# First full version: fused recommender forward pass (embedding lookups, factorization machine, three-layer MLP, softmax) in raw Bass with hand-placed semaphores and split float32r matmuls

A Trainium2 kernel in raw Bass, reviewed for correctness before it was run.

## The reference

~~~python
import numpy as np
import jax
import jax.numpy as jnp
def _softmax(x, axis=-1):
    return jax.nn.softmax(x, axis=axis)
def _gelu(x):
    return jax.nn.gelu(x, approximate=True)
def _silu(x):
    return jax.nn.silu(x)
def _sigmoid(x):
    return jax.nn.sigmoid(x)
def _layernorm(x, axis=-1, eps=1e-05):
    m = jnp.mean(x, axis=axis, keepdims=True)
    v = jnp.var(x, axis=axis, keepdims=True)
    return (x - m) / jnp.sqrt(v + eps)
def _scatter_add(tgt, idx, src, axis=0):
    return tgt.at[idx].add(src)
def _segment_sum(src, seg, n):
    return jax.ops.segment_sum(src, seg, n)
kernel_name = 'mk_rec_standalone_d1_rec_r8_88d6e7'
def setup_inputs(seed: int=0):
    np.random.seed(seed)
    _w = jnp.asarray
    def _rec_inputs():
        import jax
        import jax.numpy as jnp
        _rk = jax.random.key(seed)
        r_visual = 0.000121155 + 1.00018 * jax.random.normal(jax.random.fold_in(_rk, 1), (2048, 256), jnp.float32)
        r_user_id = jax.random.randint(jax.random.fold_in(_rk, 2), (2048,), 79, 999919, jnp.int32)
        r_hour = jax.random.randint(jax.random.fold_in(_rk, 3), (2048,), 0, 24, jnp.int32)
        r_scale = jax.random.uniform(jax.random.fold_in(_rk, 4), (2048, 1), jnp.float32, 0.0, 0.999884)
        r_gender = jax.random.randint(jax.random.fold_in(_rk, 5), (2048,), 0, 2, jnp.int32)
        r_age = jax.random.randint(jax.random.fold_in(_rk, 6), (2048,), 0, 8, jnp.int32)
        r_attribute = jax.random.randint(jax.random.fold_in(_rk, 7), (2048,), 0, 40, jnp.int32)
        return (r_visual, r_user_id, r_hour, r_scale, r_gender, r_age, r_attribute)
    r_visual, r_user_id, r_hour, r_scale, r_gender, r_age, r_attribute = _rec_inputs()
    def _L0_rec_setup():
        import jax, jax.numpy as jnp
        import numpy as np
        NUM_USERS = 125000
        NUM_AGES = 8
        NUM_ATTR = 40
        FACE_K = 64
        VISUAL_DIM = 256
        HIDDEN = 512
        BATCH = 2048
        VOCAB = NUM_USERS + 24 + 2 + NUM_AGES + NUM_ATTR
        key = jax.random.key(seed)
        ks = jax.random.split(key, 24)
        s = 0.02
        inp = {'user_id': jax.random.randint(ks[0], (BATCH,), 0, NUM_USERS), 'hour': jax.random.randint(ks[1], (BATCH,), 0, 24), 'visual': jax.random.normal(ks[2], (BATCH, VISUAL_DIM), jnp.float32), 'scale': jax.random.uniform(ks[3], (BATCH, 1), jnp.float32), 'gender': jax.random.randint(ks[4], (BATCH,), 0, 2), 'age': jax.random.randint(ks[5], (BATCH,), 0, NUM_AGES), 'attribute': jax.random.randint(ks[6], (BATCH,), 0, NUM_ATTR), 'user_emb': jax.random.normal(ks[7], (NUM_USERS, FACE_K), jnp.float32) * s, 'hour_emb': jax.random.normal(ks[8], (24, FACE_K), jnp.float32) * s, 'gender_emb': jax.random.normal(ks[9], (2, FACE_K), jnp.float32) * s, 'age_emb': jax.random.normal(ks[10], (NUM_AGES, FACE_K), jnp.float32) * s, 'attr_emb': jax.random.normal(ks[11], (NUM_ATTR, FACE_K), jnp.float32) * s, 'visu_w': jax.random.normal(ks[12], (FACE_K, VISUAL_DIM), jnp.float32) * s, 'visu_b': jnp.zeros((FACE_K,), jnp.float32), 'fm_w': jax.random.normal(ks[13], (2, VOCAB), jnp.float32) * s, 'fm_b': jnp.zeros((2,), jnp.float32), 'w1': jax.random.normal(ks[14], (HIDDEN, 6 * FACE_K), jnp.float32) * s, 'b1': jnp.zeros((HIDDEN,), jnp.float32), 'w2': jax.random.normal(ks[15], (HIDDEN, HIDDEN), jnp.float32) * s, 'b2': jnp.zeros((HIDDEN,), jnp.float32), 'w3': jax.random.normal(ks[16], (2, HIDDEN), jnp.float32) * s, 'b3': jnp.zeros((2,), jnp.float32)}
        return inp
    _L0_rec_all = _L0_rec_setup()
    _L0_rec_in = {k: v for k, v in _L0_rec_all.items() if k in ('user_emb', 'hour_emb', 'gender_emb', 'age_emb', 'attr_emb', 'visu_w', 'visu_b', 'fm_w', 'fm_b', 'w1', 'b1', 'w2', 'b2', 'w3', 'b3')}
    del _L0_rec_all
    return {'r_visual': r_visual, 'r_user_id': r_user_id, 'r_hour': r_hour, 'r_scale': r_scale, 'r_gender': r_gender, 'r_age': r_age, 'r_attribute': r_attribute, 'L0_rec_user_emb': _L0_rec_in['user_emb'], 'L0_rec_hour_emb': _L0_rec_in['hour_emb'], 'L0_rec_gender_emb': _L0_rec_in['gender_emb'], 'L0_rec_age_emb': _L0_rec_in['age_emb'], 'L0_rec_attr_emb': _L0_rec_in['attr_emb'], 'L0_rec_visu_w': _L0_rec_in['visu_w'], 'L0_rec_visu_b': _L0_rec_in['visu_b'], 'L0_rec_fm_w': _L0_rec_in['fm_w'], 'L0_rec_fm_b': _L0_rec_in['fm_b'], 'L0_rec_w1': _L0_rec_in['w1'], 'L0_rec_b1': _L0_rec_in['b1'], 'L0_rec_w2': _L0_rec_in['w2'], 'L0_rec_b2': _L0_rec_in['b2'], 'L0_rec_w3': _L0_rec_in['w3'], 'L0_rec_b3': _L0_rec_in['b3']}
def reference(r_visual, r_user_id, r_hour, r_scale, r_gender, r_age, r_attribute, L0_rec_user_emb, L0_rec_hour_emb, L0_rec_gender_emb, L0_rec_age_emb, L0_rec_attr_emb, L0_rec_visu_w, L0_rec_visu_b, L0_rec_fm_w, L0_rec_fm_b, L0_rec_w1, L0_rec_b1, L0_rec_w2, L0_rec_b2, L0_rec_w3, L0_rec_b3):
    import jax
    import jax.numpy as jnp
    def _L0_rec_ref(user_id, hour, visual, scale, gender, age, attribute, user_emb, hour_emb, gender_emb, age_emb, attr_emb, visu_w, visu_b, fm_w, fm_b, w1, b1, w2, b2, w3, b3):
        import jax, jax.numpy as jnp
        import numpy as np
        NUM_USERS = 125000
        NUM_AGES = 8
        NUM_ATTR = 40
        FACE_K = 64
        VISUAL_DIM = 256
        HIDDEN = 512
        BATCH = 2048
        VOCAB = NUM_USERS + 24 + 2 + NUM_AGES + NUM_ATTR
        B = user_id.shape[0]
        cols = jnp.stack([user_id, NUM_USERS + hour, NUM_USERS + 24 + gender, NUM_USERS + 24 + 2 + age, NUM_USERS + 24 + 2 + NUM_AGES + attribute], axis=1)
        linear_part = fm_w[:, cols].sum(axis=2).T + fm_b
        user = user_emb[user_id]
        hr = hour_emb[hour]
        face = jnp.stack([gender_emb[gender], attr_emb[attribute], age_emb[age]], axis=1)
        face = scale[:, None, :] * jnp.tanh(face)
        embeddings = jnp.concatenate([user[:, None, :], hr[:, None, :], face], axis=1)
        so = jnp.square(embeddings.sum(axis=1)) - jnp.square(embeddings).sum(axis=1)
        second_order = 0.5 * so.sum(axis=1)
        fm = linear_part + second_order[:, None]
        vis = visual @ visu_w.T + visu_b
        x = jnp.concatenate([embeddings.reshape(B, 5 * FACE_K), vis], axis=1)
        x = jax.nn.relu(x @ w1.T + b1)
        x = jax.nn.relu(x @ w2.T + b2)
        x = x @ w3.T + b3
        return jax.nn.softmax(fm + x, axis=1)
    y = _L0_rec_ref(r_user_id, r_hour, r_visual, r_scale, r_gender, r_age, r_attribute, L0_rec_user_emb, L0_rec_hour_emb, L0_rec_gender_emb, L0_rec_age_emb, L0_rec_attr_emb, L0_rec_visu_w, L0_rec_visu_b, L0_rec_fm_w, L0_rec_fm_b, L0_rec_w1, L0_rec_b1, L0_rec_w2, L0_rec_b2, L0_rec_w3, L0_rec_b3)
    return y
_drawn_inputs = setup_inputs
def setup_inputs(seed=0):
    import zlib
    import numpy as np
    out = dict(_drawn_inputs(seed))
    spreads = {'L0_rec_visu_b': (0.0, 0.8),
     'L0_rec_fm_b': (0.0, 0.662),
     'L0_rec_b1': (0.0, 0.8),
     'L0_rec_b2': (0.0, 2.0),
     'L0_rec_b3': (0.0, 0.697)}
    factors = {'r_visual': 8.0,
     'r_scale': 8.0,
     'L0_rec_user_emb': 24.539,
     'L0_rec_hour_emb': 25.325,
     'L0_rec_gender_emb': 8.0,
     'L0_rec_age_emb': 8.0,
     'L0_rec_attr_emb': 8.0,
     'L0_rec_visu_w': 8.0,
     'L0_rec_w1': 8.0,
     'L0_rec_w2': 8.0,
     'L0_rec_fm_w': 8.0}
    for name, (base, spread) in spreads.items():
        noise = np.random.default_rng([zlib.crc32(name.encode()), seed]).standard_normal(out[name].shape)
        drawn = base * np.exp(spread * noise) if base else spread * noise
        out[name] = jnp.asarray(drawn.astype(out[name].dtype))
    for name, factor in factors.items():
        out[name] = (out[name] * factor).astype(out[name].dtype)
    return out
~~~

## The kernel

A first version; none has passed the check yet.

The kernel runs the whole model on one core in eight groups of 256 rows, with each engine's program pipelined against the others through counting semaphores and two-slot buffers. The small-field embedding tables are folded into the first layer, so one-hot matrices replace those gathers, and user rows come by indirect DMA. Layers 1 and 2 and the factorization-machine lookups use float32r matmuls on high and low parts to keep near-fp32 accuracy. The second-order term is built from sums and squared norms, and the last layer and softmax run on VectorE and ScalarE.

~~~python
import concourse.bass as bass
from concourse import mybir
from contextlib import ExitStack
P = 128
ROWS = 2048
GROUP = 256
TILES_PER_GROUP = GROUP // P
GROUPS = ROWS // GROUP
TILES = ROWS // P
EMB = 64
VIS = 256
HIDDEN = 512
KT = HIDDEN // P
FIELD_SIZES = (24, 2, 8, 40)
LOOKUP = sum(FIELD_SIZES)
BIAS_ROWS = 2
ROWS_A = LOOKUP + BIAS_ROWS
ROWS_B = LOOKUP - FIELD_SIZES[0]
ROWS_X = ROWS_A + ROWS_B
USERS = 125000
VOCAB = USERS + LOOKUP
FM_COLS = 2 * EMB + 4
def rec_program(nc, visual, user_ids, code_rows, scale_rows, scale_cols, user_emb, fm_user,
                hidden1_w, fold_w, fold_tables, bias_onehot, b1_row, lookup_rows, linear_rows,
                visu_w, visu_b, w2, b2_rows, w3, row_consts, identity, out):
    fp32 = mybir.dt.float32
    fp32r = mybir.dt.float32r
    i32 = mybir.dt.int32
    ALU = mybir.AluOpType
    ACT = mybir.ActivationFunctionType
    AX = mybir.AxisListType.X
    ctx = ExitStack()
    with ctx:
        def sb(name, shape, dt=fp32):
            return ctx.enter_context(nc.sbuf_tensor(name, shape, dt))
        def pb(name, shape, dt=fp32):
            return ctx.enter_context(nc.psum_tensor(name, shape, dt))
        def sem(name):
            return ctx.enter_context(nc.semaphore(name))
        def r(ap):
            return ap.bitcast(fp32r)
        ids = sb("ids", [P, TILES], i32)
        codes = sb("codes", [ROWS_X, ROWS], i32)
        scale_b = sb("scale_b", [ROWS_X, ROWS])
        scale_c = sb("scale_c", [P, TILES])
        vis_in = sb("vis_in", [P, 2, ROWS])
        consts = sb("consts", [P, 5])
        ident = sb("ident", [P, P])
        w1_raw = sb("w1_raw", [P, HIDDEN])
        fold_w_sb = sb("fold_w_sb", [P, 2, HIDDEN])
        fold_t = sb("fold_t", [P, 2, ROWS_X])
        bias_hot = sb("bias_hot", [1, ROWS_X])
        b1_sb = sb("b1_sb", [1, HIDDEN])
        tab = sb("tab", [ROWS_A, FM_COLS])
        visw = sb("visw", [P, 2, EMB])
        visb = sb("visb", [P, 1])
        w2_raw = sb("w2_raw", [P, KT, HIDDEN])
        b2_raw = sb("b2_raw", [2, HIDDEN])
        w3_b = sb("w3_b", [P, 2, HIDDEN])
        w1_hi = sb("w1_hi", [P, HIDDEN])
        w1_lo = sb("w1_lo", [P, HIDDEN])
        w2_hi = sb("w2_hi", [P, KT, HIDDEN])
        w2_lo = sb("w2_lo", [P, KT, HIDDEN])
        fold_hi = sb("fold_hi", [ROWS_X, HIDDEN])
        fold_lo = sb("fold_lo", [ROWS_X, HIDDEN])
        tab_hi = sb("tab_hi", [ROWS_A, FM_COLS])
        tab_lo = sb("tab_lo", [ROWS_A, FM_COLS])
        b2_hi = sb("b2_hi", [2, HIDDEN])
        b2_tmp = sb("b2_tmp", [2, HIDDEN])
        b2_split = sb("b2_split", [2, HIDDEN])
        ones2 = sb("ones2", [2, P])
        id_neg = sb("id_neg", [P, 2, TILES])
        id_wrap = sb("id_wrap", [P, 2, TILES])
        emb_idx = sb("emb_idx", [P, TILES], i32)
        fm_idx = sb("fm_idx", [P, TILES], i32)
        user_rows = sb("user_rows", [P, TILES, EMB])
        fm_rows = sb("fm_rows", [P, TILES, 2])
        user_pad = sb("user_pad", [P, 2, TILES_PER_GROUP, P])
        sc_hi = sb("sc_hi", [ROWS_X, 2, GROUP])
        sc_raw = sb("sc_raw", [ROWS_X, 2, GROUP])
        sc_part = sb("sc_part", [ROWS_X, 2, GROUP])
        hot_scaled = sb("hot_scaled", [ROWS_X, 2, GROUP])
        hot = sb("hot", [ROWS_A, 2, GROUP])
        xa_hi = sb("xa_hi", [P, 2, GROUP])
        xa_lo = sb("xa_lo", [P, 2, GROUP])
        h_hi = sb("h_hi", [P, 2, KT, GROUP])
        h_lo = sb("h_lo", [P, 2, KT, GROUP])
        face_scaled = sb("face_scaled", [P, 2, TILES_PER_GROUP, EMB])
        fm_sum = sb("fm_sum", [P, TILES, EMB])
        fm_small = sb("fm_small", [P, TILES, 4])
        fm_total = sb("fm_total", [P, TILES, EMB])
        fm_sq = sb("fm_sq", [P, TILES, EMB])
        user_sq = sb("user_sq", [P, TILES, EMB])
        sum_sq = sb("sum_sq", [P, TILES])
        user_norm = sb("user_norm", [P, TILES])
        scale2 = sb("scale2", [P, TILES])
        norms = sb("norms", [P, 4, TILES])
        base_lin = sb("base_lin", [P, TILES, 2])
        base = sb("base", [P, TILES, 2])
        dot_sink = sb("dot_sink", [P, 4, 2, HIDDEN])
        mlp = sb("mlp", [P, TILES, 2])
        logits = sb("logits", [P, TILES, 2])
        top = sb("top", [P, TILES])
        shifted = sb("shifted", [P, TILES, 2])
        expd = sb("expd", [P, TILES, 2])
        denom = sb("denom", [P, TILES])
        inv = sb("inv", [P, TILES])
        probs = sb("probs", [P, TILES, 2])
        ps_xa = pb("ps_xa", [P, 512])
        ps_h = [pb(f"ps_h{j}", [P, 2, GROUP]) for j in range(2)]
        ps_fm = pb("ps_fm", [P, 512])
        ps_l2 = [pb(f"ps_l2_{j}", [P, HIDDEN]) for j in range(4)]
        ids_in = sem("ids_in")
        first_in = sem("first_in")
        second_in = sem("second_in")
        rest_in = sem("rest_in")
        vis_first_in = sem("vis_first_in")
        vis_second_in = sem("vis_second_in")
        vis_rest_in = sem("vis_rest_in")
        consts_in = sem("consts_in")
        ident_in = sem("ident_in")
        visw_in = sem("visw_in")
        w1_in = sem("w1_in")
        fold_in = sem("fold_in")
        tab_in = sem("tab_in")
        w2_in = [sem(f"w2_in{k}") for k in range(2)]
        w3_in = sem("w3_in")
        b2_in = sem("b2_in")
        scale_c_in = sem("scale_c_in")
        user_in = [sem(f"user_in{p}") for p in range(2)]
        fm_rows_in = sem("fm_rows_in")
        out_done = sem("out_done")
        dve_step = sem("dve_step")
        act_step = sem("act_step")
        pool_step = sem("pool_step")
        pad_zeroed = sem("pad_zeroed")
        emb_idx_ready = sem("emb_idx_ready")
        fm_idx_ready = sem("fm_idx_ready")
        tables_tanh = sem("tables_tanh")
        fold_done = sem("fold_done")
        fold_hi_done = sem("fold_hi_done")
        fold_lo_done = sem("fold_lo_done")
        w1_hi_done = sem("w1_hi_done")
        w1_lo_done = sem("w1_lo_done")
        w2_hi_done = sem("w2_hi_done")
        w2_lo_done = sem("w2_lo_done")
        tab_hi_done = sem("tab_hi_done")
        tab_lo_done = sem("tab_lo_done")
        b2_parts_done = sem("b2_parts_done")
        b2_done = sem("b2_done")
        ones_done = sem("ones_done")
        pad_ready = sem("pad_ready")
        scale_parts = sem("scale_parts")
        scale_merged = sem("scale_merged")
        hots_ready = sem("hots_ready")
        xa_ready = sem("xa_ready")
        xa_hi_done = sem("xa_hi_done")
        xa_lo_done = sem("xa_lo_done")
        h_ready = sem("h_ready")
        h_hi_done = sem("h_hi_done")
        h_lo_done = sem("h_lo_done")
        fm_ready = sem("fm_ready")
        fm_face_done = sem("fm_face_done")
        fm_taken = sem("fm_taken")
        l2_ready = sem("l2_ready")
        l2_free = sem("l2_free")
        user_norm_done = sem("user_norm_done")
        sum_sq_done = sem("sum_sq_done")
        logits_shifted = sem("logits_shifted")
        exp_done = sem("exp_done")
        probs_done = sem("probs_done")
        LOOP_STEPS = GROUPS - 2
        def in_loop(eng, step):
            with eng.Fori(0, LOOP_STEPS // 2) as i:
                for parity in range(2):
                    step(i * 2 + parity, parity, True, True)
            step(GROUPS - 2, 0, True, False)
            step(GROUPS - 1, 1, False, False)
        def cols(g):
            return bass.ds(g * GROUP, GROUP)
        def tiles(g):
            return bass.ds(g * TILES_PER_GROUP, TILES_PER_GROUP)
        block = ctx.enter_context(nc.Block())
        @block.sync
        def _(sp):
            def rows(lo, hi, arrived):
                sp.dma_start(codes[:, lo:hi], code_rows[:, lo:hi]).then_inc(arrived, 16)
                sp.dma_start(scale_b[:, lo:hi], scale_rows[:, lo:hi]).then_inc(arrived, 16)
            sp.dma_start(ids[:], user_ids).then_inc(ids_in, 16)
            sp.dma_start(consts[:], row_consts).then_inc(consts_in, 16)
            rows(0, GROUP, first_in)
            sp.dma_start(ident[:], identity).then_inc(ident_in, 16)
            sp.dma_start(vis_in[:, :, 0:GROUP], visual[:, :, 0:GROUP]).then_inc(vis_first_in, 16)
            for k in range(2):
                sp.dma_start(w2_raw[:, 2 * k:2 * k + 2, :], w2[:, 2 * k:2 * k + 2, :]).then_inc(w2_in[k], 16)
            rows(GROUP, 2 * GROUP, second_in)
            sp.dma_start(vis_in[:, :, GROUP:2 * GROUP], visual[:, :, GROUP:2 * GROUP]).then_inc(vis_second_in, 16)
            sp.dma_start(w3_b[:], w3.rearrange("(a j) n -> a j n", a=1).to_broadcast([P, 2, HIDDEN])).then_inc(w3_in, 16)
            sp.dma_start(scale_c[:], scale_cols).then_inc(scale_c_in, 16)
            rows(2 * GROUP, ROWS, rest_in)
            sp.dma_start(vis_in[:, :, 2 * GROUP:ROWS], visual[:, :, 2 * GROUP:ROWS]).then_inc(vis_rest_in, 16)
            sp.wait_ge(probs_done, 1)
            sp.dma_start(out, probs[:]).then_inc(out_done, 16)
            sp.wait_ge(out_done, 16)
        @block.gpsimd
        def _(pool):
            nc.gpsimd.memset(user_pad[:], 0.0).then_inc(pad_zeroed, 1)
            pool.wait_ge(emb_idx_ready, 1)
            for t in range(TILES):
                g = t // TILES_PER_GROUP
                if t % TILES_PER_GROUP == 0 and g >= 2:
                    pool.wait_ge(user_in[g % 2], 16 * TILES_PER_GROUP * (g // 2))
                nc.gpsimd.indirect_dma_start(
                    out=user_rows[:, t, :], out_offset=None, in_=user_emb,
                    in_offset=bass.IndirectOffsetOnAxis(ap=emb_idx[:, t:t + 1], axis=0),
                ).then_inc(user_in[g % 2], 16)
            pool.wait_ge(fm_idx_ready, 1)
            for t in range(TILES):
                nc.gpsimd.indirect_dma_start(
                    out=fm_rows[:, t, :], out_offset=None, in_=fm_user,
                    in_offset=bass.IndirectOffsetOnAxis(ap=fm_idx[:, t:t + 1], axis=0),
                ).then_inc(fm_rows_in, 16)
            for p in range(2):
                pool.wait_ge(user_in[p], 16 * TILES // 2)
            nc.gpsimd.tensor_tensor(out=user_sq[:], in0=user_rows[:], in1=user_rows[:],
                                    op=ALU.mult).then_inc(user_norm_done, 1)
            half = TILES // 2
            for n in range(2):
                part = slice(n * half, (n + 1) * half)
                pool.wait_ge(fm_taken, (n + 1) * GROUPS // 2)
                nc.gpsimd.tensor_tensor(out=fm_total[:, part, :], in0=fm_sum[:, part, :],
                                        in1=user_rows[:, part, :], op=ALU.add).then_inc(pool_step, 1)
                pool.wait_ge(pool_step, n + 1)
                nc.gpsimd.tensor_tensor(out=fm_sq[:, part, :], in0=fm_total[:, part, :],
                                        in1=fm_total[:, part, :], op=ALU.mult).then_inc(sum_sq_done, 1)
        @block.scalar
        def _(act):
            act.dma_start(fold_t[:], fold_tables).then_inc(fold_in, 16)
            act.dma_start(fold_w_sb[:], fold_w).then_inc(fold_in, 16)
            act.dma_start(bias_hot[:], bias_onehot).then_inc(fold_in, 16)
            act.dma_start(b1_sb[:], b1_row).then_inc(fold_in, 16)
            act.dma_start(visw[:], visu_w).then_inc(visw_in, 16)
            act.dma_start(visb[:], visu_b).then_inc(visw_in, 16)
            act.dma_start(w1_raw[:], hidden1_w).then_inc(w1_in, 16)
            act.dma_start(tab[:, 0:2 * EMB], lookup_rows).then_inc(tab_in, 16)
            act.dma_start(tab[:, 2 * EMB:2 * EMB + 2], linear_rows).then_inc(tab_in, 16)
            act.dma_start(b2_raw[:], b2_rows).then_inc(b2_in, 16)
            def scale_split(g, parity):
                nc.scalar.activation(r(sc_hi[:, parity, :]), scale_b[:, cols(g)], ACT.Copy)
                nc.scalar.mul(sc_raw[:, parity, :], scale_b[:, cols(g)],
                              consts[0:ROWS_X, 2:3]).then_inc(scale_parts, 1)
            def pad_copy(g, parity):
                act.wait_ge(user_in[parity], pad_level(g, parity))
                nc.scalar.activation(user_pad[:, parity, :, EMB:P], user_rows[:, tiles(g), :],
                                     ACT.Copy).then_inc(pad_ready, 1)
            def pad_level(g, parity):
                return (g - parity) * (16 * TILES_PER_GROUP // 2) + 16 * TILES_PER_GROUP
            act.wait_ge(fold_in, 64)
            nc.scalar.activation(fold_t[EMB:P, 0, :], fold_t[EMB:P, 0, :], ACT.Tanh)
            nc.scalar.activation(fold_t[:, 1, :], fold_t[:, 1, :], ACT.Tanh).then_inc(tables_tanh, 1)
            act.wait_ge(w1_in, 16)
            nc.scalar.activation(r(w1_hi[:]), w1_raw[:], ACT.Copy).then_inc(w1_hi_done, 1)
            act.wait_ge(consts_in, 16)
            act.wait_ge(first_in, 32)
            scale_split(0, 0)
            act.wait_ge(fold_done, 1)
            nc.scalar.activation(r(fold_hi[:]), ps_l2[0][0:ROWS_X, :], ACT.Copy).then_inc(fold_hi_done, 1)
            act.wait_ge(pad_zeroed, 1)
            pad_copy(0, 0)
            act.wait_ge(visw_in, 32)
            act.wait_ge(xa_ready, 1)
            nc.scalar.activation(r(xa_hi[:, 0, :]), ps_xa[:, 0:GROUP], ACT.Identity,
                                 bias=visb[:, 0:1]).then_inc(xa_hi_done, 1)
            for k in range(KT):
                if k % 2 == 0:
                    act.wait_ge(w2_in[k // 2], 16)
                nc.scalar.activation(r(w2_hi[:, k, :]), w2_raw[:, k, :], ACT.Copy).then_inc(w2_hi_done, 1)
            act.wait_ge(b2_in, 16)
            nc.scalar.activation(r(b2_hi[:]), b2_raw[:], ACT.Copy)
            nc.scalar.mul(b2_tmp[:], b2_raw[:], consts[0:2, 4:5]).then_inc(b2_parts_done, 1)
            act.wait_ge(tab_in, 32)
            nc.scalar.activation(tab[:, EMB:2 * EMB], tab[:, EMB:2 * EMB], ACT.Tanh).then_inc(act_step, 1)
            act.wait_ge(act_step, 1)
            nc.scalar.activation(dot_sink[0:ROWS_A, 3, 0, 0:EMB], tab[:, 0:EMB], ACT.Square,
                                 accum_out=tab[:, 2 * EMB + 2:2 * EMB + 3])
            nc.scalar.activation(dot_sink[0:ROWS_A, 3, 1, 0:EMB], tab[:, EMB:2 * EMB], ACT.Square,
                                 accum_out=tab[:, 2 * EMB + 3:2 * EMB + 4]).then_inc(act_step, 1)
            act.wait_ge(act_step, 2)
            nc.scalar.activation(r(tab_hi[:]), tab[:], ACT.Copy).then_inc(tab_hi_done, 1)
            act.wait_ge(second_in, 32)
            scale_split(1, 1)
            pad_copy(1, 1)
            def hidden_hi(g, parity):
                for j in range(2):
                    act.wait_ge(h_ready, g * 2 + j + 1)
                    nc.scalar.activation(r(h_hi[:, parity, 2 * j:2 * j + 2, :]), ps_h[j][:],
                                         ACT.Relu).then_inc(h_hi_done, 1)
            hidden_hi(0, 0)
            def step(g, parity, front, codes_ahead):
                if not front:
                    return
                nxt = 1 - parity
                act.wait_ge(xa_ready, g + 2)
                nc.scalar.activation(r(xa_hi[:, nxt, :]), ps_xa[:, 0:GROUP], ACT.Identity,
                                     bias=visb[:, 0:1]).then_inc(xa_hi_done, 1)
                if codes_ahead:
                    pad_copy(g + 2, parity)
                    act.wait_ge(rest_in, 32)
                    act.wait_ge(scale_merged, g + 1)
                    scale_split(g + 2, parity)
                hidden_hi(g + 1, nxt)
            in_loop(act, step)
            act.wait_ge(logits_shifted, 1)
            nc.scalar.activation(expd[:], shifted[:], ACT.Exp).then_inc(exp_done, 1)
        @block.vector
        def _(dve):
            linked = [0]
            def link(ins):
                linked[0] += 1
                ins.then_inc(dve_step, 1)
                dve.wait_ge(dve_step, linked[0])
            dve.wait_ge(ids_in, 16)
            for n, size in enumerate((USERS, VOCAB)):
                last = nc.vector.tensor_scalar(id_neg[:, n, :], ids[:], 0.0, float(size), ALU.is_lt, ALU.mult)
            link(last)
            for n in range(2):
                last = nc.vector.tensor_tensor(id_wrap[:, n, :], id_neg[:, n, :], ids[:], ALU.add)
            link(last)
            nc.vector.tensor_scalar(emb_idx[:], id_wrap[:, 0, :], 0.0, float(USERS - 1), ALU.max,
                                    ALU.min).then_inc(emb_idx_ready, 1)
            nc.vector.tensor_scalar(fm_idx[:], id_wrap[:, 1, :], 0.0, float(VOCAB - 1), ALU.max,
                                    ALU.min).then_inc(fm_idx_ready, 1)
            nc.vector.memset(ones2[:], 1.0).then_inc(ones_done, 1)
            nc.vector.memset(inv[:], 0.0).then_inc(l2_free, 4)
            def make_hots(g, parity):
                dve.wait_ge(scale_parts, g + 1)
                nc.vector.scalar_tensor_tensor(out=sc_part[:, parity, :], in0=sc_hi[:, parity, :],
                                               scalar=consts[0:ROWS_X, 1:2], in1=sc_raw[:, parity, :],
                                               op0=ALU.mult, op1=ALU.add).then_inc(scale_merged, 1)
                nc.vector.tensor_scalar(r(hot[:, parity, :]), codes[0:ROWS_A, cols(g)],
                                        consts[0:ROWS_A, 0:1], None, ALU.is_equal)
                dve.wait_ge(scale_merged, g + 1)
                nc.vector.scalar_tensor_tensor(out=r(hot_scaled[:, parity, :]), in0=codes[:, cols(g)],
                                               scalar=consts[0:ROWS_X, 0:1], in1=sc_part[:, parity, :],
                                               op0=ALU.is_equal, op1=ALU.mult).then_inc(hots_ready, 1)
            def inputs_lo(g, parity):
                dve.wait_ge(xa_hi_done, g + 1)
                nc.vector.scalar_tensor_tensor(out=r(xa_lo[:, parity, :]), in0=ps_xa[:, 0:GROUP],
                                               scalar=visb[:, 0:1], in1=xa_hi[:, parity, :],
                                               op0=ALU.add, op1=ALU.subtract).then_inc(xa_lo_done, 1)
            def hidden_lo(g, parity):
                for j in range(2):
                    dve.wait_ge(h_hi_done, g * 2 + j + 1)
                    nc.vector.scalar_tensor_tensor(out=r(h_lo[:, parity, 2 * j:2 * j + 2, :]), in0=ps_h[j][:],
                                                   scalar=0.0, in1=h_hi[:, parity, 2 * j:2 * j + 2, :],
                                                   op0=ALU.max, op1=ALU.subtract).then_inc(h_lo_done, 1)
            def fm_take(g, parity):
                dve.wait_ge(fm_ready, g + 1)
                ps = ps_fm[:, 0:TILES_PER_GROUP * FM_COLS].rearrange("p (t c) -> p t c", c=FM_COLS)
                nc.vector.tensor_copy(fm_small[:, tiles(g), :], ps[:, :, 2 * EMB:FM_COLS])
                for t in range(TILES_PER_GROUP):
                    last = nc.vector.tensor_scalar(face_scaled[:, parity, t, :], ps[:, t, EMB:2 * EMB],
                                                   scale_c[:, bass.ds(g * TILES_PER_GROUP + t, 1)], None, ALU.mult)
                last.then_inc(fm_face_done, 1)
                dve.wait_ge(fm_face_done, g + 1)
                nc.vector.tensor_tensor(out=fm_sum[:, tiles(g), :], in0=ps[:, :, 0:EMB],
                                        in1=face_scaled[:, parity, :, :], op=ALU.add).then_inc(fm_taken, 1)
            def output_dots(g, parity, t):
                dve.wait_ge(l2_ready, g * 2 + t + 1)
                dve.wait_ge(l2_free, g * 2 + t + 1)
                for j in range(2):
                    last = nc.vector.scalar_tensor_tensor(
                        out=dot_sink[:, 2 * parity + t, j, :], in0=ps_l2[2 * parity + t][:], scalar=0.0, in1=w3_b[:, j, :],
                        op0=ALU.max, op1=ALU.mult, accum_out=mlp[:, bass.ds(g * 2 + t, 1), j])
                last.then_inc(l2_free, 1)
            dve.wait_ge(consts_in, 16)
            dve.wait_ge(first_in, 32)
            make_hots(0, 0)
            dve.wait_ge(w1_hi_done, 1)
            nc.vector.tensor_tensor(r(w1_lo[:]), w1_raw[:], w1_hi[:], ALU.subtract).then_inc(w1_lo_done, 1)
            dve.wait_ge(fold_hi_done, 1)
            nc.vector.tensor_tensor(r(fold_lo[:]), ps_l2[0][0:ROWS_X, :], fold_hi[:],
                                    ALU.subtract).then_inc(fold_lo_done, 1)
            dve.wait_ge(visw_in, 32)
            inputs_lo(0, 0)
            for k in range(KT):
                dve.wait_ge(w2_hi_done, k + 1)
                nc.vector.tensor_tensor(r(w2_lo[:, k, :]), w2_raw[:, k, :], w2_hi[:, k, :],
                                        ALU.subtract).then_inc(w2_lo_done, 1)
            dve.wait_ge(b2_parts_done, 1)
            nc.vector.scalar_tensor_tensor(out=r(b2_split[:]), in0=b2_hi[:], scalar=consts[0:2, 3:4],
                                           in1=b2_tmp[:], op0=ALU.mult, op1=ALU.add).then_inc(b2_done, 1)
            dve.wait_ge(tab_hi_done, 1)
            nc.vector.tensor_tensor(r(tab_lo[:]), tab[:], tab_hi[:], ALU.subtract).then_inc(tab_lo_done, 1)
            hidden_lo(0, 0)
            dve.wait_ge(second_in, 32)
            make_hots(1, 1)
            dve.wait_ge(scale_c_in, 16)
            fm_take(0, 0)
            dve.wait_ge(w3_in, 16)
            def step(g, parity, front, codes_ahead):
                nxt = 1 - parity
                if front:
                    inputs_lo(g + 1, nxt)
                    if codes_ahead:
                        dve.wait_ge(rest_in, 32)
                        dve.wait_ge(fm_ready, g + 1)
                        make_hots(g + 2, parity)
                output_dots(g, parity, 0)
                if front:
                    hidden_lo(g + 1, nxt)
                    fm_take(g + 1, nxt)
                output_dots(g, parity, 1)
            with dve.Fori(0, LOOP_STEPS // 2) as i:
                for parity in range(2):
                    step(i * 2 + parity, parity, True, True)
            step(GROUPS - 2, 0, True, False)
            dve.wait_ge(user_norm_done, 1)
            nc.vector.reduce_sum(user_norm[:], user_sq[:], axis=AX)
            nc.vector.tensor_tensor(scale2[:], scale_c[:], scale_c[:], ALU.mult)
            dve.wait_ge(fm_rows_in, 16 * TILES)
            dve.wait_ge(fm_taken, GROUPS)
            nc.vector.tensor_tensor(base_lin[:], fm_small[:, :, 0:2], fm_rows[:], ALU.add)
            dve.wait_ge(sum_sq_done, 2)
            link(nc.vector.reduce_sum(sum_sq[:], fm_sq[:], axis=AX))
            nc.vector.tensor_tensor(norms[:, 0, :], user_norm[:], fm_small[:, :, 2], ALU.add)
            link(nc.vector.tensor_tensor(norms[:, 1, :], scale2[:], fm_small[:, :, 3], ALU.mult))
            link(nc.vector.tensor_tensor(norms[:, 2, :], norms[:, 0, :], norms[:, 1, :], ALU.add))
            link(nc.vector.tensor_tensor(norms[:, 3, :], sum_sq[:], norms[:, 2, :], ALU.subtract))
            for j in range(2):
                last = nc.vector.scalar_tensor_tensor(out=base[:, :, j], in0=norms[:, 3, :], scalar=0.5,
                                                      in1=base_lin[:, :, j], op0=ALU.mult, op1=ALU.add)
            link(last)
            step(GROUPS - 1, 1, False, False)
            dve.wait_ge(l2_free, 4 + TILES)
            link(nc.vector.tensor_tensor(logits[:], mlp[:], base[:], ALU.add))
            link(nc.vector.tensor_tensor(top[:], logits[:, :, 0], logits[:, :, 1], ALU.max))
            for j in range(2):
                last = nc.vector.tensor_tensor(shifted[:, :, j], logits[:, :, j], top[:], ALU.subtract)
            last.then_inc(logits_shifted, 1)
            dve.wait_ge(exp_done, 1)
            link(nc.vector.tensor_tensor(denom[:], expd[:, :, 0], expd[:, :, 1], ALU.add))
            link(nc.vector.reciprocal(inv[:], denom[:]))
            for j in range(2):
                last = nc.vector.tensor_tensor(probs[:, :, j], expd[:, :, j], inv[:], ALU.mult)
            last.then_inc(probs_done, 1)
        @block.tensor
        def _(pe):
            def front(g, parity):
                pe.wait_ge(pad_ready, g + 1)
                for t in range(TILES_PER_GROUP):
                    nc.tensor.transpose(ps_xa[:, t * P:(t + 1) * P], user_pad[:, parity, t, :], ident[:])
                for k in range(2):
                    last = nc.tensor.matmul(ps_xa[0:EMB, 0:GROUP], visw[:, k, :], vis_in[:, k, cols(g)],
                                            start=(k == 0), stop=(k == 1))
                last.then_inc(xa_ready, 1)
            def layer1(g, parity):
                pe.wait_ge(hots_ready, g + 1)
                pe.wait_ge(xa_lo_done, g + 1)
                for m in range(KT):
                    o = ps_h[m // 2][:, m % 2, :]
                    mc = slice(m * P, (m + 1) * P)
                    nc.tensor.matmul(o, r(fold_hi[:, mc]), r(hot_scaled[:, parity, :]), start=True, stop=False)
                    nc.tensor.matmul(o, r(fold_lo[0:ROWS_A, mc]), r(hot_scaled[0:ROWS_A, parity, :]),
                                     start=False, stop=False)
                    nc.tensor.matmul(o, r(w1_hi[:, mc]), r(xa_hi[:, parity, :]), start=False, stop=False)
                    nc.tensor.matmul(o, r(w1_lo[:, mc]), r(xa_hi[:, parity, :]), start=False, stop=False)
                    last = nc.tensor.matmul(o, r(w1_hi[:, mc]), r(xa_lo[:, parity, :]), start=False, stop=True)
                    if m % 2 == 1:
                        last.then_inc(h_ready, 1)
            def lookups(g, parity):
                for t in range(TILES_PER_GROUP):
                    o = ps_fm[:, t * FM_COLS:(t + 1) * FM_COLS]
                    h = r(hot[:, parity, t * P:(t + 1) * P])
                    nc.tensor.matmul(o, h, r(tab_hi[:]), start=True, stop=False)
                    last = nc.tensor.matmul(o, h, r(tab_lo[:]), start=False, stop=True)
                last.then_inc(fm_ready, 1)
            def layer2(g, parity, t):
                pe.wait_ge(l2_free, g * 2 + t + 1)
                o = ps_l2[2 * parity + t][:]
                tc = slice(t * P, (t + 1) * P)
                nc.tensor.matmul(o, r(ones2[:]), r(b2_split[:]), start=True, stop=False)
                for k in range(KT):
                    if t == 0 and k % 2 == 0:
                        pe.wait_ge(h_lo_done, g * 2 + k // 2 + 1)
                    hi = r(h_hi[:, parity, k, tc])
                    lo = r(h_lo[:, parity, k, tc])
                    nc.tensor.matmul(o, hi, r(w2_hi[:, k, :]), start=False, stop=False)
                    nc.tensor.matmul(o, hi, r(w2_lo[:, k, :]), start=False, stop=False)
                    last = nc.tensor.matmul(o, lo, r(w2_hi[:, k, :]), start=False, stop=(k == KT - 1))
                last.then_inc(l2_ready, 1)
            pe.wait_ge(tables_tanh, 1)
            o = ps_l2[0][0:ROWS_X, :]
            for n in range(2):
                nc.tensor.matmul(o, fold_t[:, n, :], fold_w_sb[:, n, :], start=(n == 0), stop=False)
            nc.tensor.matmul(o, bias_hot[:], b1_sb[:], start=False, stop=True).then_inc(fold_done, 1)
            pe.wait_ge(ident_in, 16)
            pe.wait_ge(visw_in, 32)
            pe.wait_ge(vis_first_in, 16)
            front(0, 0)
            pe.wait_ge(fold_lo_done, 1)
            pe.wait_ge(w1_lo_done, 1)
            layer1(0, 0)
            pe.wait_ge(tab_lo_done, 1)
            lookups(0, 0)
            pe.wait_ge(vis_second_in, 16)
            pe.wait_ge(ones_done, 1)
            pe.wait_ge(b2_done, 1)
            pe.wait_ge(w2_lo_done, KT)
            def step(g, parity, front_too, _):
                nxt = 1 - parity
                if front_too:
                    if parity == 1:
                        pe.wait_ge(vis_rest_in, 16)
                    front(g + 1, nxt)
                layer2(g, parity, 0)
                if front_too:
                    layer1(g + 1, nxt)
                    pe.wait_ge(fm_taken, g + 1)
                    lookups(g + 1, nxt)
                layer2(g, parity, 1)
            in_loop(pe, step)
def kernel(r_visual, r_user_id, r_hour, r_scale, r_gender, r_age, r_attribute, L0_rec_user_emb,
           L0_rec_hour_emb, L0_rec_gender_emb, L0_rec_age_emb, L0_rec_attr_emb, L0_rec_visu_w,
           L0_rec_visu_b, L0_rec_fm_w, L0_rec_fm_b, L0_rec_w1, L0_rec_b1, L0_rec_w2, L0_rec_b2,
           L0_rec_w3, L0_rec_b3):
    import numpy as np
    import concourse.bacc as bacc
    from concourse.bass_utils import run_bass_kernel_spmd
    f32 = np.float32
    visual = np.asarray(r_visual).T.reshape(2, P, ROWS).transpose(1, 0, 2)
    by_tile = lambda a: np.asarray(a).reshape(TILES, P).T
    ids = [np.asarray(a)[None, :] for a in (r_hour, r_gender, r_age, r_attribute)]
    repeated = [np.repeat(a, n, axis=0) for a, n in zip(ids, FIELD_SIZES)]
    code_rows = np.concatenate(repeated + [np.zeros((BIAS_ROWS, ROWS), ids[0].dtype)] + repeated[1:])
    scale = np.asarray(r_scale).reshape(1, ROWS)
    scale_rows = np.concatenate([np.ones((FIELD_SIZES[0], ROWS), f32), np.repeat(scale, ROWS_B, axis=0),
                                 np.ones((BIAS_ROWS, ROWS), f32), np.repeat(scale, ROWS_B, axis=0)])
    numbers = [np.arange(n) for n in FIELD_SIZES]
    row_consts = np.zeros((P, 5), f32)
    row_consts[0:ROWS_X, 0] = np.concatenate(numbers + [np.zeros(BIAS_ROWS)] + numbers[1:])
    row_consts[0:ROWS_A, 1] = 1.0
    row_consts[ROWS_A:ROWS_X, 1] = -1.0
    row_consts[ROWS_A:ROWS_X, 2] = 1.0
    row_consts[0:2, 3] = (1.0, -1.0)
    row_consts[0:2, 4] = (0.0, 1.0)
    w1t = np.asarray(L0_rec_w1).T
    user_w, hour_w, gender_w, attr_w, age_w, vis_w = (w1t[n * EMB:(n + 1) * EMB] for n in range(6))
    hidden1_w = np.concatenate([vis_w, user_w])
    fold_w = np.stack([np.concatenate([hour_w, age_w]), np.concatenate([gender_w, attr_w])], axis=1)
    hour, gender, age, attr = (np.asarray(a) for a in (L0_rec_hour_emb, L0_rec_gender_emb,
                                                       L0_rec_age_emb, L0_rec_attr_emb))
    starts = np.cumsum((0,) + FIELD_SIZES)
    fold_tables = np.zeros((P, 2, ROWS_X), f32)
    lookup_rows = np.zeros((ROWS_A, 2 * EMB), f32)
    for n, (table, place) in enumerate(((hour, (0, 0)), (gender, (0, 1)), (age, (EMB, 0)), (attr, (EMB, 1)))):
        top, pair = place
        at = starts[n]
        fold_tables[top:top + EMB, pair, at:at + len(table)] = table.T
        lookup_rows[at:at + len(table), (0 if n == 0 else EMB):][:, :EMB] = table
        if n:
            at += ROWS_A - FIELD_SIZES[0]
            fold_tables[top:top + EMB, pair, at:at + len(table)] = table.T
    bias_onehot = np.zeros((1, ROWS_X), f32)
    bias_onehot[0, LOOKUP] = 1.0
    fm_rows = np.asarray(L0_rec_fm_w).T
    linear_rows = np.concatenate([fm_rows[USERS:], np.asarray(L0_rec_fm_b)[None, :], np.asarray(L0_rec_b3)[None, :]])
    arrays = {
        "visual": visual,
        "user_ids": by_tile(r_user_id),
        "code_rows": code_rows,
        "scale_rows": scale_rows,
        "scale_cols": by_tile(r_scale),
        "user_emb": L0_rec_user_emb,
        "fm_user": fm_rows,
        "hidden1_w": hidden1_w,
        "fold_w": fold_w,
        "fold_tables": fold_tables,
        "bias_onehot": bias_onehot,
        "b1_row": np.asarray(L0_rec_b1)[None, :],
        "lookup_rows": lookup_rows,
        "linear_rows": linear_rows,
        "visu_w": np.asarray(L0_rec_visu_w).T.reshape(2, P, EMB).transpose(1, 0, 2),
        "visu_b": np.concatenate([np.asarray(L0_rec_visu_b), np.zeros(EMB, f32)])[:, None],
        "w2": np.asarray(L0_rec_w2).T.reshape(KT, P, HIDDEN).transpose(1, 0, 2),
        "b2_rows": np.repeat(np.asarray(L0_rec_b2)[None, :], 2, axis=0),
        "w3": L0_rec_w3,
        "row_consts": row_consts,
        "identity": np.eye(P, dtype=f32),
    }
    arrays = {name: np.ascontiguousarray(a) for name, a in arrays.items()}
    nc = bacc.Bacc("TRN2", target_bir_lowering=False, num_devices=1)
    aps = [nc.dram_tensor(name, a.shape, mybir.dt.from_np(a.dtype), kind="ExternalInput").ap()
           for name, a in arrays.items()]
    out = nc.dram_tensor("out", (P, TILES, 2), mybir.dt.float32, kind="ExternalOutput").ap()
    rec_program(nc, *aps, out)
    result = run_bass_kernel_spmd(nc, [arrays], core_ids=[0])
    return result.results[0]["out"].transpose(1, 0, 2).reshape(ROWS, 2)
~~~

## The check

The check is the build for the chip, then a run in the instruction-level simulator with its race detector on. The run must end, and the outputs must be finite and agree with the reference within bounds. The ways it can end:

A. it passes
B. a data race: two accesses to the same memory (SBUF, PSUM or DRAM) that nothing orders, a PSUM bank conflict among them
C. a semaphore race: a wait that different increments can meet, or an increment or clear that is not ordered with a wait and can change what the wait sees
D. deadlock or hang: instructions wait on each other for ever, whether the build finds the cycle, the simulator stops, or the run times out
E. NaN or inf turns up in an output or on the way
F. wrong values: finite, but they differ from the reference by more than the check allows
G. a read of memory that was never written or still holds another tile's data, or an access out of bounds
H. the build refuses the kernel: no space, an operand or instruction that the hardware rules do not allow, or a check of the builder such as low-precision accumulation
I. the chip stops the program with an error

## The review, before the run

**Space.** PSUM use is `ps_xa`, two `ps_h`, `ps_fm` and four `ps_l2`, which is exactly 8 banks. SBUF adds up to roughly 160 KiB per partition, which fits.

**ps_xa.** PE writes it in `front(g+1)`. ACT reads it, then DVE reads it after `xa_hi_done`. PE has already passed `pe.wait_ge(xa_lo_done, g + 1)` in `layer1(g)`, so both reads are over. The visual matmul overwrites only partitions 0:64, so the transposed user rows in 64:128 survive.

**ps_h.** `layer1(g+1)` follows `layer2(g, parity, 0)`, which waits `h_lo_done` at 2g+1 and 2g+2. That covers DVE's reads and, through `h_hi_done`, ACT's reads. Each accumulation group finishes before the next `start=True` in its bank.

**ps_fm.** `pe.wait_ge(fm_taken, g + 1)` precedes `lookups(g+1)`. Safe.

**ps_l2.** `then_inc(l2_free, 4)` seeds four free banks. Tile k waits for k+1, so tile 4 needs 5, the first dot. DVE's own wait at the same level orders reuse of `dot_sink`. The total is 4+16=20, matching `4 + TILES`. The fold's use of bank 0 ends at `fold_lo_done`, which PE awaits before `layer1(0)`.

**Two-slot SBUF buffers.**
- `user_pad` and `xa_hi`: ACT rewrites after `xa_ready >= g+2`, behind `front(g)` and `layer1(g)` in PE order.
- `sc_hi` and `sc_raw`: guarded by `scale_merged >= g+1`.
- `hot`, `hot_scaled`, `sc_part`: guarded by `fm_ready >= g+1`, since `lookups(g)` follows `layer1(g)`.
- `h_hi`, `h_lo`: guarded by `h_ready` of the next group, behind `layer2(g-1)`.
- `face_scaled`: ordered by `fm_taken`, then PE, then `fm_ready`.
- ACT's scratch use of `dot_sink` slot 3 is ordered before DVE's fourth dot by `tab_hi_done`.

**DMA counts.** `fold_in` 64, `visw_in` 32, `tab_in` 32 and each row load 32 are full totals. For `user_in`, Pool awaits the previous same-parity group before issuing more, so levels 32, 64, 96 and 128 are unambiguous. `pad_level` gives 32 for g=0 and g=1, 64 for g=2, and 128 for g=7. `fm_rows_in` is awaited at 256.

**Deadlock.** The prelude was traced across PE, ACT and DVE, then steps 0 and 1, the loop's remaining trips and the tails for g=6 and g=7. Every wait is met by work that does not depend on the waiter. `fm_taken` reaches 8 in `step(GROUPS - 2, …)`, before DVE waits for it and for `sum_sq_done`.

**Same-engine dependencies.** The `link` calls, `act_step`, `pool_step`, `fm_face_done`, `scale_merged` and the last `l2_free` wait cover the read-after-write pairs. Earlier instructions of a group rely on in-order completion.

**Layout and indices.** W1 slices follow user, hour, gender, attr, age, vis. Fold pairs are hour/age and gender/attr, and tanh skips only the hour block. Rows 76:126 repeat the scaled fields with the low part of the scale. The bias row 74 sees code 0 and scale 1. User ids exceed 125000; the kernel wraps negatives and clamps to `USERS-1` and `VOCAB-1`, matching JAX indexing. `tab` has all 132 columns written, and `mlp` and `user_pad` are fully written.

**Numerics.** The dropped low-by-low products are tiny. The second-order term is common to both classes and cancels in the softmax. The maximum is subtracted before `Exp`.

**Least trusted place.** `nc.vector.memset(ones2[:], 1.0)` is the only producer of a float32r matmul operand not written through `r(...)`. The value 1.0 needs no rounding, so arithmetic is safe, but a build check that demands rounded producers would refuse it. The increment by 4 on a compute instruction is a second builder risk, since the Trainium skill's overview page says compute semaphores increment by 1. Neither is shown to be refused.

Chances: A 60%, B 6%, C 3%, D 3%, E 1%, F 5%, G 2%, H 19%, I 1%.

Forecast: A

## The result

The version passed the check.

## Why

The pass rests on a chain of semaphore levels that come out exact when traced by hand. No earlier try and no run with a part left out is shown, so each slip below is reasoned from the code and was not run.

**The layer-2 banks.** `nc.vector.memset(inv[:], 0.0).then_inc(l2_free, 4)` seeds four free banks, and every tile adds one at `last.then_inc(l2_free, 1)`. Tile k waits for k+1 on both PE and DVE. Tile 4 returns to `ps_l2[0]` and needs level 5, which only the dots of tile 0 supply. The final count is 4+16=20, as `dve.wait_ge(l2_free, 4 + TILES)` asks. With a seed of 5, level 5 would no longer stand for those dots, though other waits, such as `xa_lo_done` in `layer1(2)`, would still hold PE behind them; and the last wait could pass before the dots of tile 15 had landed.

**The borrowed bank.** The fold result also sits in `ps_l2[0]`. ScalarE reads it, then VectorE behind `fold_hi_done`. PE passes `pe.wait_ge(fold_lo_done, 1)` before it reaches any `layer2`. Without that wait, the order of VectorE's read before the first `layer2` write would rest on later VectorE increments, such as `xa_lo_done`.

**ps_xa.** It has a single slot. `front(g+1)` rewrites it only after `layer1(g)` has waited for `xa_lo_done`, and VectorE's read in `inputs_lo` itself follows ScalarE's through `xa_hi_done`. Moving `front` ahead of that `layer1` would leave VectorE's read unordered; ScalarE's would still be ordered by `pad_ready`, since the `pad_copy` for group g+1 follows it in ScalarE's program.

**Shared PSUM banks.** In `ps_fm` and each `ps_h`, two accumulation groups share a bank. Each group ends before the next `start=True`, which clears written-bits over the bank but leaves finished data. Interleaving the two groups would turn the first group's next add into an overwrite.

**User rows.** Two gathers share `user_in[parity]`, but waiters ask only for full totals. Pool's `pool.wait_ge(user_in[g % 2], 16 * TILES_PER_GROUP * (g // 2))` keeps the next same-parity group from being issued early. `pad_level` gives 32 for groups 0 and 1, 64 for 2 and 3, and 128 for 7. Without Pool's wait, increments of a later group could help fill an earlier level.

**Split operands.** For the one-hot rows, `row_consts` columns 1 and 2 make rows 0:76 hold the rounded scale and rows 76:126 the remainder. `fold_hi` meets both parts and `fold_lo` only the first 76 rows, so only low-by-low products are dropped. Bias row 74 gets code 0 and scale 1.

**Build.** `nc.vector.memset(ones2[:], 1.0)` feeds a float32r matmul without `r(...)` at the producer, and `l2_free` rises by 4 on a compute instruction. The pass shows that both were accepted here.

**What stays open.**
- The second-order term is added equally to both classes and cancels in the softmax. A finite error common to both, anywhere in `fm_total`, `fm_sq`, `user_sq` or `norms`, could pass unnoticed.
- Ids are drawn from 79 upward, so the negative wrap is never exercised. About seven in eight exceed 125000 and clamp to the last user row, so only about 256 of the 2048 batch rows gather any other user row.
- The margin inside the bounds is not shown.

## On a chip

A simulator pass does not show that dense completion increments from several engines are harmless on silicon: the Trainium skill's page "VectorE: DVE Perf Modes" describes a trn2 bug in which high-rate increments from one engine can deadlock another. Whether this kernel's rate comes near that is not run, and nothing shown settles how closely the simulator's float32r rounding and activation results match the chip's.

## The review in hindsight

The forecast was right. The deciding step was checking levels with numbers, such as "Tile k waits for k+1, so tile 4 needs 5, the first dot" and the `pad_level` values, and following each slot's reuse through PE's program order.

The largest doubt was H at 19%, on `ones2` and the increment of 4. The review said that neither was shown to be refused and kept A ahead; the build accepted both.

One point could have been taken further. The review notes that the second-order term "is common to both classes and cancels in the softmax" only as a comfort about numerics. The same fact means the output comparison barely tests that branch, so the correctness of its values rests on reading alone. Likewise, it says that the kernel "wraps negatives", but with ids starting at 79 no run of these inputs reaches that path.

## What to carry to other kernels

When a counting semaphore hands out a ring of banks, compute the seed, the level that the first reuse needs and the final total, and check that each level can be met only by the release it stands for. When DMAs in flight share a semaphore, wait only for full totals and hold back the next batch until the earlier one has landed. Ask also which branches the output can see: a term that cancels in the result, or a path the inputs never reach, does not have its values tested by a pass.
